# A change to a kernel

A Trainium2 kernel in raw Bass. Each change is traced through the code before it is run; then its result is given, and at the end why.

## The inputs

The reference program's inputs, by name, type and shape:

~~~text
x: float32 [3125, 256]
src: int32 [50000]
dst: int32 [50000]
L0_gnn_W1: float32 [3, 256, 256]
L0_gnn_b1: float32 [3, 256]
L0_gnn_W2: float32 [3, 256, 256]
L0_gnn_b2: float32 [3, 256]
L0_gnn_eps: float32 [3]
L0_gnn_gamma: float32 [3, 256]
L0_gnn_beta: float32 [3, 256]
L0_mix_w_qkv: float32 [256, 768]
L0_mix_b_qkv: float32 [768]
L0_mix_norm_g: float32 [256]
L0_mix_norm_b: float32 [256]
L0_mix_w_fc1: float32 [256, 768]
L0_mix_b_fc1: float32 [768]
L0_mix_w_fc2: float32 [768, 256]
L0_mix_b_fc2: float32 [256]
L0_ffn_router_w: float32 [8, 256]
L0_ffn_w1: float32 [8, 256, 256]
L0_ffn_b1: float32 [8, 256]
L0_ffn_w2: float32 [8, 256, 256]
L0_ffn_b2: float32 [8, 256]
~~~

## The kernel

This version passes the check below. Parts that the changes do not touch are left out, as marked.

~~~python
import concourse.bass as bass
from concourse import mybir
from contextlib import ExitStack
def pipelined(eng, steps, count, unroll=2, head=2):
    lag = max(l for l, _ in steps)
    start = -(-(lag + head) // unroll) * unroll
    end = count // unroll * unroll
    def peeled(i):
        for l, fn in steps:
            if 0 <= i - l < count:
                fn(i - l, (i - l) % unroll, (i - l) // unroll)
    if end - start < 2 * unroll:
        for i in range(count + lag):
            peeled(i)
        return
    for i in range(start):
        peeled(i)
    with eng.Fori(start // unroll, end // unroll) as turn:
        for u in range(unroll):
            for l, fn in steps:
                slot = (u - l) % unroll
                back = (u - l - slot) // unroll
                fn(turn * unroll + (u - l), slot, turn + back)
    for i in range(end, count + lag):
        peeled(i)
def graph_block_kernel(nc, x, src, dst, gW1, gb1, gW2, gb2, geps, ggamma, gbeta,
# ... lines 27 to 33 left out
    AX = mybir.AxisListType
    N, D = x.shape
    E = src.shape[0]
    L = gW1.shape[0]
    X = router_w.shape[0]
    F = w_fc1.shape[1]
    P = 125
    NT = N // P
    KD = D // 128
    KF = F // 128
    HD = 64
    ET = E // P
# ... lines 46 to 48 left out
    KW = 17
    WIN = 128 * KW
# ... lines 51 to 54 left out
    with ctx:
# ... lines 56 to 58 left out
        def sem(name):
            return ctx.enter_context(nc.semaphore(name))
        def sems(name, n=2):
            return [ctx.enter_context(nc.semaphore(f"{name}{i}")) for i in range(n)]
        ident = sb("ident", [128, 128])
        zT = sb("zT", [128, KD, N])
# ... lines 65 to 67 left out
        st = sb("st", [P, 2, 6])
        mv = sb("mv", [P, 2, 2])
        ve = sb("ve", [P, 2])
        rs = sb("rs", [P, 2])
        b1c = sb("b1c", [128, KD])
        sorted_ok = sb("sorted_ok", [1, 1])
        fast = sb("fast", [1, 1], i32)
        arena = sb("arena", [128, NT * NT * P // 2 + 1])
        work = sb("work", [128, 4864])
        def carve(area, at=0):
            where = [at]
            def take(parts, *shape, dt=fp32):
                n = 1
                for d in shape:
                    n *= d
                words = n if dt in (fp32, i32) else (n + 1) // 2
                v = area[0:parts, where[0]:where[0] + words]
                where[0] += words
                assert where[0] <= area.shape[1], (where, area.shape)
                if dt != fp32:
                    v = v.bitcast(dt)[:, 0:n]
                if len(shape) == 2:
                    v = v.rearrange("p (a b) -> p a b", a=shape[0])
                if len(shape) == 3:
                    v = v.rearrange("p (a b c) -> p a b c", a=shape[0], b=shape[1])
                return v
            return take
        table = arena[0:P, 0:NT * NT * P // 2 + 1].bitcast(fp16)[:, 0:NT * NT * P].rearrange(
            "p (j i d) -> p j i d", j=NT, i=NT)
        take = carve(work)
        tin = take(P, 2, D)
        xn = take(P, 2, D + 1)
        pre = take(P, 2, D)
        base = take(P, 2, D)
        res = take(P, 2, D)
        tTs = take(128, 2, KD, P)
        W1 = take(128, KD, D)
        W2 = take(128, KD, D)
        b2bc = take(P, D)
        gabc = take(P, D)
# ... lines 108 to 114 stand in the diff
        bqkv = take(1, 3 * D)
        bqcol = take(128, KD)
# ... lines 117 to 122 left out
        bf2 = take(P, D)
# ... lines 124 to 131 left out
        arec = take(128, KD)
        wqT = take(128, KD, D)
# ... lines 134 to 139 stand in the diff
        dst_next = take(P, 1, dt=i32)
        dst_nextf = take(P, 1)
        ones_col = take(P, ET)
        cmp_ = take(P, ET)
        cnt = take(P, NT)
        lo = take(1, NT + 1)
        span = take(1, NT)
        sflag = take(1, 4)
        start_f = take(1, NT)
        start_i = take(1, NT, dt=i32)
        wsrc = take(128, NT * KW, dt=i32)
        wdst = take(128, NT * KW, dt=i32)
# ... lines 152 to 157 left out
        take = carve(work)
# ... lines 159 to 175 left out
        take = carve(arena, (NT - 1) * NT * P // 2)
# ... lines 177 to 180 left out
        take = carve(arena)
# ... lines 182 to 188 left out
        take = carve(arena)
        tin3 = take(P, 2, D)
        gTe = take(128, 2, KD, P)
        tT = take(128, KD, N)
        acc = take(P, NT, D)
# ... lines 194 to 206 left out
        eb1 = take(128, X, KD)
# ... lines 208 to 214 stand in the diff
        s_hi, s_lo = sem("s_hi"), sem("s_lo")
        w_ld, w_pool, w_dve, w_pe, w_win = sem("w_ld"), sem("w_pool"), sem("w_dve"), sem("w_pe"), sem("w_win")
        b_oh, b_s2, b_s4, b_ov, b_rank, b_x = sem("b_oh"), sem("b_s2"), sem("b_s4"), sem("b_ov"), sem("b_rank"), sem("b_x")
        b_rk, b_or, b_v, b_vs, b_g, b_tab, b_ev = (sem("b_rk"), sem("b_or"), sem("b_v"), sem("b_vs"), sem("b_g"),
                                                   sem("b_tab"), sem("b_ev"))
        w_step, w_tri = sem("w_step"), sem("w_tri")
# ... lines 221 to 228 stand in the diff
        a_tab, a_iota, a_idx, a_oh, a_mm, a_add = (sem("a_tab"), sem("a_iota"), sem("a_idx"), sem("a_oh"),
                                                   sem("a_mm"), sem("a_add"))
        a_dst = sem("a_dst")
        a_row = sems("a_row")
        l_w, l_open = sem("l_w"), sem("l_open")
        l_ld = sems("l_ld"); l_st = sems("l_st")
        l_m1, l_re, l_m2, l_hb, l_pre = sem("l_m1"), sem("l_re"), sem("l_m2"), sem("l_hb"), sem("l_pre")
        l_bn, l_mv, l_ve, l_rs, l_nrm = sem("l_bn"), sem("l_mv"), sem("l_ve"), sem("l_rs"), sem("l_nrm")
        l_ga, l_be, l_h, l_hT, l_zT = sem("l_ga"), sem("l_be"), sem("l_h"), sem("l_hT"), sem("l_zT")
        e_w = sem("e_w")
        t_ld = sems("t_ld"); t_ld2 = sems("t_ld2")
        t_x2, t_bn, t_mv, t_ve, t_rs, t_t = (sem("t_x2"), sem("t_bn"), sem("t_mv"), sem("t_ve"), sem("t_rs"), sem("t_t"))
        t_acc, t_T, t_Ts, t_cp, t_lg, t_lgs = (sem("t_acc"), sem("t_T"), sem("t_Ts"), sem("t_cp"), sem("t_lg"), sem("t_lgs"))
        r_d, r_a, r_p = sem("r_d"), sem("r_a"), sem("r_p")
        c_sl, c_T, c_Ts, c_b, c_acc = sem("c_sl"), sem("c_T"), sem("c_Ts"), sem("c_b"), sem("c_acc")
        x_m1, x_g, x_m2, x_acc, x_out = sem("x_m1"), sem("x_g"), sem("x_m2"), sem("x_acc"), sem("x_out")
        past = {e.engine: sem(f"past_{n}") for n, e in (('sp', nc.sync), ('pe', nc.tensor), ('dve', nc.vector),
                                                        ('act', nc.scalar), ('pool', nc.gpsimd))}
# ... lines 247 to 252 stand in the diff
            return t[:, bass.ds(j, 1), :].rearrange("p a k -> p k a").broadcast_to([128, KW, NT])
# ... lines 254 to 263 stand in the diff
            sp.dma_start(bqcol[:, :], b_qkv[0:D].rearrange("(k p) -> p k", p=128)).then_inc(s_wld, 16)
# ... lines 265 to 269 left out
            sp.dma_start(bf2[:, :], b_fc2.rearrange("(a n) -> a n", a=1).broadcast_to([P, D])).then_inc(s_wld, 16)
# ... lines 271 to 302 stand in the diff
            sp.wait_ge(b_flag, 1)
            with sp.Fori(0, L) as l:
                sp.sem_inc(l_open, 1)
                sp.dma_start(W1[:, :, :], gW1[bass.ds(l, 1), :, :].rearrange("a (k p) n -> p (a k) n", p=128)).then_inc(l_w, 16)
                sp.dma_start(W2[:, :, :], gW2[bass.ds(l, 1), :, :].rearrange("a (k p) n -> p (a k) n", p=128)).then_inc(l_w, 16)
                sp.dma_start(b1c[:, :], gb1[bass.ds(l, 1), :].rearrange("a (k p) -> p (a k)", p=128)).then_inc(l_w, 16)
                sp.dma_start(b2bc[:, :], gb2[bass.ds(l, 1), :].broadcast_to([P, D])).then_inc(l_w, 16)
                sp.dma_start(gabc[:, :], ggamma[bass.ds(l, 1), :].broadcast_to([P, D])).then_inc(l_w, 16)
                sp.dma_start(bebc[:, :], gbeta[bass.ds(l, 1), :].broadcast_to([P, D])).then_inc(l_w, 16)
                def load_h(t, s, turn):
                    if not (isinstance(t, int) and t < 2):
                        sp.wait_ge(l_hb, l * NT + t - 1)
                    sp.dma_start(tin[:, s, :], h_dram[rows_of(t), :]).then_inc(l_ld[s], 16)
                def store_h(t, s, turn):
                    sp.wait_ge(l_h, l * NT + t + 1)
                    sp.dma_start(h_dram[rows_of(t), :], res[:, s, :]).then_inc(l_st[s], 16)
# ... lines 319 to 337 left out
            def load_t(t, s, turn):
                if not (isinstance(t, int) and t < 2):
                    sp.wait_ge(t_x2, t - 1)
                sp.dma_start(tin[:, s, :], h_dram[rows_of(t), :]).then_inc(t_ld[s], 16)
                sp.dma_start(tin3[:, s, :], acc_dram[rows_of(t), :]).then_inc(t_ld2[s], 16)
            pipelined(sp, [(0, load_t)], NT)
            def store_out(t, s, turn):
                sp.wait_ge(x_acc, X * (t + 1))
                sp.dma_start(out[rows_of(t), :], acc[:, bass.ds(t, 1), :].rearrange("p a d -> p (a d)")).then_inc(x_out, 16)
            pipelined(sp, [(0, store_out)], NT)
            sp.wait_ge(x_out, 16 * NT)
        @block.tensor
# ... lines 350 to 357 stand in the diff
                return isinstance(t, int) and t == NT - 1
            def norm_x(t, s, turn):
                pe.wait_ge(s_xn, t + 1)
                if not (isinstance(t, int) and t < 2):
                    pe.wait_ge(s_zT, t - 1)
                for k in range(KD):
                    i = nc.tensor.transpose(bank[s][:, k * P:(k + 1) * P], xn[:, s, k * 128:(k + 1) * 128], ident[0:P, 0:P])
                i.then_inc(s_xT, 1)
                for k in range(KD):
# ... lines 367 to 373 stand in the diff
            for k in range(KD):
                i = mm(bank[4][0:1, k * 128:(k + 1) * 128], lhsT=Gs[:, k, D:D + 1], rhs=ident[:, :], start=True, stop=True)
# ... lines 376 to 407 left out
            for m in range(KD):
                for a in range(KD):
                    mm(bank[m][:, a * 128:(a + 1) * 128], lhsT=wqT[:, a, m * 128:(m + 1) * 128], rhs=attnT[:, a, :],
                       start=True, stop=True)
            for a in range(KD):
                i = mm(bank[4][0:1, a * 128:(a + 1) * 128], lhsT=bqcol[:, a:a + 1], rhs=attnT[:, a, :], start=True, stop=True)
            i.then_inc(f_pe, 1)
# ... lines 415 to 427 stand in the diff
                    pe.wait_ge(m_pre, t)
                for k in range(KD):
                    i = mm(bank[2][0:P, 0:D], lhsT=tTs[:, s, k, :], rhs=Mw[:, k, :], start=(k == 0), stop=(k == KD - 1))
                i.then_inc(m_xf, 1)
            def mix_hT(t, s, turn):
                pe.wait_ge(m_hm, t + 1)
# ... lines 434 to 438 left out
            def mix_f1(t, s, turn):
# ... lines 440 to 442 left out
                for m in range(KF):
                    o = bank[4 + 2 * s + m // 4][:, m % 4 * P:(m % 4 + 1) * P]
                    for k in range(KD):
                        i = mm(o, lhsT=fc1[:, k, m * 128:(m + 1) * 128], rhs=hmT[:, s, k, :], start=(k == 0), stop=(k == KD - 1))
                i.then_inc(m_f1, 1)
            def mix_f2(t, s, turn):
                pe.wait_ge(m_g, t + 1)
                if not (isinstance(t, int) and t == 0):
                    pe.wait_ge(m_out, t)
# ... lines 452 to 458 stand in the diff
                if not (isinstance(j, int) and j < 2):
                    pe.wait_ge(b_x, j - 1)
                mm(bank[s][:, 0:KW * NT], lhsT=tri[:, :], rhs=OH[:, s, NT:], start=True, stop=False)
                for k in range(1, KW, 4):
                    i = mm(bank[s][:, k * NT:KW * NT], lhsT=ones16[:, :], rhs=S4[:, s, 0:(KW - k) * NT],
# ... lines 464 to 489 left out
            with pe.Fori(0, L) as l:
# ... lines 491 to 547 left out
                def h_T(t, s, turn):
                    pe.wait_ge(l_h, l * NT + t + 1)
                    if not (isinstance(t, int) and t < 2):
                        pe.wait_ge(l_zT, l * NT + t - 1)
                    for k in range(KD):
                        i = nc.tensor.transpose(bank[4 + s][:, k * P:(k + 1) * P], res[:, s, k * 128:(k + 1) * 128], ident[0:P, 0:P])
                    i.then_inc(l_hT, 1)
                pipelined(pe, [(7, h_T), (2, mlp2), (0, mlp1)], NT)
                pe.wait_ge(l_zT, (l + 1) * NT)
            pe.wait_ge(e_w, 16 * 9)
# ... lines 558 to 564 stand in the diff
            def tok_lg(t, s, turn):
                pe.wait_ge(t_Ts, t + 1)
                if not (isinstance(t, int) and t < 2):
                    pe.wait_ge(t_lgs, t - 1)
# ... lines 569 to 575 stand in the diff
                    pe.wait_ge(c_Ts, t - 1)
                nc.tensor.transpose(bank[4 + s][0:X, 0:P], cslot[:, s, :], ident[0:P, 0:P]).then_inc(c_T, 1)
            def cmb_b(t, s, turn):
                pe.wait_ge(c_Ts, t + 1)
# ... lines 580 to 586 stand in the diff
                s = e % 2
# ... lines 588 to 602 left out
            pipelined(pe, [(2, exp2), (0, exp1)], NT * X, unroll=X)
        @block.vector
        def _(dve):
            v = nc.vector
            v.memset(xn[:, :, D:D + 1], 1.0).then_inc(s_const, 1)
# ... lines 608 to 644 stand in the diff
            def norm(t, s, turn):
                dve.wait_ge(s_rs, t + 1)
                if not (isinstance(t, int) and t < 2):
# ... lines 648 to 659 stand in the diff
            i.then_inc(f_dve, 1)
# ... lines 661 to 680 left out
            v.tensor_scalar(amax[:, :], amax[:, :], -float(HD) ** -0.5, None, ALU.mult).then_inc(f_dve, 1)
# ... lines 682 to 691 left out
                v.tensor_copy(Mw[:, m, :], bank[m][:, 0:D])
# ... lines 693 to 703 stand in the diff
                dve.wait_ge(m_bn, t + 1)
                alone(dve)
                v.bn_aggr(mv[:, s, :], st[:, s, :]).then_inc(m_mv, 1)
            def mix_norm(t, s, turn):
                dve.wait_ge(m_rs, t + 1)
                if not (isinstance(t, int) and t < 2):
                    dve.wait_ge(m_hT, t - 1)
# ... lines 711 to 719 stand in the diff
            step(v.tensor_copy(wdf[:, :], wdst[:, :]))
            step(v.tensor_tensor(wdf[:, :], wdf[:, :], wbase[:, :], ALU.subtract))
            step(v.tensor_scalar(wt1[:, :], wdf[:, :], 0.0, None, ALU.is_ge))
            step(v.scalar_tensor_tensor(valid[:, :], wdf[:, :], float(P), wt1[:, :], ALU.is_lt, ALU.mult))
            step(v.tensor_scalar(wt1[:, :], wsf[:, :], 1.0 / P, -(0.5 - 0.5 / P), ALU.mult, ALU.add))
# ... lines 725 to 727 left out
            dve.wait_ge(m_out, NT)
            dve.wait_ge(m_st[0], 16 * (NT - NT // 2))
            dve.wait_ge(m_st[1], 16 * (NT // 2))
# ... lines 731 to 789 left out
            with dve.Fori(0, L) as l:
# ... lines 791 to 826 left out
                def pre_ln(t, s, turn):
# ... lines 828 to 831 left out
                    v.tensor_tensor(pre[:, s, :], bank[2 + s][0:P, 0:D], base[:, s, :], ALU.add).then_inc(l_pre, 1)
                def stats_ln(t, s, turn):
                    dve.wait_ge(l_pre, l * NT + t + 1)
                    v.bn_stats(st[:, s, :], pre[:, s, :]).then_inc(l_bn, 1)
                    dve.wait_ge(l_bn, l * NT + t + 1)
                    alone(dve)
                    v.bn_aggr(mv[:, s, :], st[:, s, :]).then_inc(l_mv, 1)
                def ln(t, s, turn):
# ... lines 840 to 842 left out
                    v.scalar_tensor_tensor(xn[:, s, 0:D], pre[:, s, :], mv[:, s, 0:1], gabc[:, :], ALU.subtract,
                                           ALU.mult).then_inc(l_nrm, 1)
                    dve.wait_ge(l_nrm, l * NT + t + 1)
                    v.scalar_tensor_tensor(xn[:, s, 0:D], xn[:, s, 0:D], rs[:, s:s + 1], bebc[:, :], ALU.mult,
                                           ALU.add).then_inc(l_be, 1)
# ... lines 848 to 856 stand in the diff
            def tok_n(t, s, turn):
                dve.wait_ge(t_rs, t + 1)
# ... lines 859 to 869 stand in the diff
                i.then_inc(r_d, 1)
# ... lines 871 to 898 left out
            v.tensor_tensor(comb[:, :, :], pr[:, :, :], wide(0), ALU.mult).then_inc(r_p, 1)
            def cmb_cp(t, s, turn):
                dve.wait_ge(c_T, t + 1)
# ... lines 902 to 914 stand in the diff
                s = e % 2
# ... lines 916 to 918 left out
                v.scalar_tensor_tensor(acc_of(n), bank[2 + s][0:P, 0:D],
                                       comb[:, bass.ds(n, 1), e:e + 1].rearrange("p a x -> p (a x)"),
                                       acc_of(n), ALU.mult, ALU.add).then_inc(x_acc, 1)
            pipelined(dve, [(0, exp_acc)], NT * X, unroll=X)
        @block.scalar
        def _(act):
            a = nc.scalar
            act.wait_ge(s_const, 5)
            def z0(t, s, turn):
                act.wait_ge(s_xT, t + 1)
                alone(act)
                a.activation(zT[:, :, rows_of(t)], bank[s][:, 0:KD * P].rearrange("p (k n) -> p k n", k=KD), ACT.Copy).then_inc(s_zT, 1)
            def high(t, s, turn):
# ... lines 932 to 938 stand in the diff
                    r = slice(hh * HD, (hh + 1) * HD)
                    i = a.activation(attn[r, b, r], bank[7][r, b * 128 + hh * HD:b * 128 + (hh + 1) * HD], ACT.Exp,
# ... lines 941 to 950 stand in the diff
                    act.wait_ge(m_f1, t - 1)
                a.activation(hmT[:, s, :, :], bank[1][:, 0:KD * P].rearrange("p (k n) -> p k n", k=KD), ACT.Copy).then_inc(m_hTs, 1)
            def mix_gelu(t, s, turn):
# ... lines 954 to 956 left out
                for m in range(KF):
# ... lines 958 to 964 stand in the diff
                    w = min(4, NT - 4 * g)
                    act.wait_ge(b_tab, j * NG + g + 1)
                    alone(act)
                    a.activation(table[:, bass.ds(j, 1), 4 * g:4 * g + w, :].rearrange("p a i d -> p (a i d)"),
                                 bank[4 + q][0:P, 0:w * P], ACT.Copy).then_inc(b_ev, 1)
            pipelined(act, [(0, evict)], NT)
            with act.Fori(0, L) as l:
# ... lines 972 to 979 left out
                def relu2(t, s, turn):
# ... lines 981 to 985 left out
                    a.activation(res[:, s, :], xn[:, s, 0:D], ACT.Relu).then_inc(l_h, 1)
                    act.wait_ge(l_h, l * NT + t + 1)
                    alone(act)
                    a.activation(part_of(t, 0), res[:, s, :], ACT.Copy).then_inc(l_hi, 1)
                def z_next(t, s, turn):
                    act.wait_ge(l_hT, l * NT + t + 1)
                    alone(act)
                    a.activation(zT[:, :, rows_of(t)], bank[4 + s][:, 0:KD * P].rearrange("p (k n) -> p k n", k=KD), ACT.Copy).then_inc(l_zT, 1)
                pipelined(act, [(8, z_next), (6, relu2), (1, relu1)], NT)
            def tok_Ts(t, s, turn):
# ... lines 996 to 1004 stand in the diff
            def exp_g(t, e, n):
# ... lines 1006 to 1014 left out
        def _(pool):
            g = nc.gpsimd
            g.memset(eps1[:, L:L + 1], 0.0).then_inc(s_eps, 1)
            g.memset(half[:, :], -0.5).then_inc(s_const, 1)
            g.memset(ones_row[:, :], 1.0)
            g.memset(ident[:, :], 0.0).then_inc(a_idx, 1)
# ... lines 1021 to 1024 left out
            def rsqrt(s, begin, mid, mid_n, end):
                alone(pool)
                g.tensor_scalar(ve[:, s:s + 1], mv[:, s, 1:2], EPS, None, ALU.add).then_inc(mid, 1)
                pool.wait_ge(mid, mid_n)
                g.tensor_tensor(rs[:, s:s + 1], ve[:, s:s + 1], half[0:P, :], ALU.pow).then_inc(end, 1)
            def norm_rs(t, s, turn):
                pool.wait_ge(s_mv, t + 1)
                rsqrt(s, s_mv, s_ve, t + 1, s_rs)
# ... lines 1033 to 1039 stand in the diff
                pool.wait_ge(m_ld[s], 16 * (turn + 1))
                if not (isinstance(t, int) and t < 2):
                    pool.wait_ge(m_pre, t - 1)
                g.tensor_tensor(base[:, s, :], tin[:, s, :], cbc[:, :], ALU.add).then_inc(m_xb, 1)
            def mix_rs(t, s, turn):
# ... lines 1045 to 1057 stand in the diff
            g.iota(iota1[:, :], pattern=[[1, 128]], base=1, channel_multiplier=0, allow_small_or_imprecise_dtypes=True)
            g.memset(OH[:, :, 0:NT], 0.0)
# ... lines 1060 to 1062 left out
            g.affine_select(out=tri[:, :], in_=tri[:, :], compare_op=ALU.is_gt, fill=0.0, base=0,
                            pattern=[[1, 128]], channel_multiplier=-1).then_inc(w_pool, 1)
            pool.wait_ge(w_pool, 3)
# ... lines 1066 to 1082 left out
            with pool.Fori(0, L) as l:
# ... lines 1084 to 1086 left out
                with pool.Else():
# ... lines 1088 to 1095 left out
                    for f in range(KD):
# ... lines 1097 to 1105 left out
                        if f:
                            pool.wait_ge(a_mm, (l * KD + f) * ET)
                        pipelined(pool, [(0, gather)], ET)
                pool.wait_ge(l_w, 96 * (l + 1))
                def hb(t, s, turn):
# ... lines 1111 to 1113 left out
                    g.tensor_tensor(base[:, s, :], tin[:, s, :], b2bc[:, :], ALU.add).then_inc(l_hb, 1)
# ... lines 1115 to 1117 left out
                def h_low(t, s, turn):
                    pool.wait_ge(l_hi, l * NT + t + 1)
                    alone(pool)
# ... lines 1121 to 1145 stand in the diff
                    pool.wait_ge(c_T, t - 1)
                alone(pool)
                g.tensor_copy(cslot[:, s, :], comb[:, bass.ds(t, 1), :].rearrange("p a x -> p (a x)")).then_inc(c_sl, 1)
            pipelined(pool, [(0, cmb_sl)], NT)
_INS = ['x', 'src', 'dst', 'L0_gnn_W1', 'L0_gnn_b1', 'L0_gnn_W2', 'L0_gnn_b2', 'L0_gnn_eps', 'L0_gnn_gamma',
# ... lines 1151 to 1172 left out
~~~

## The check

Each version is built for the chip and then run in the instruction-level simulator with its race detector on. The run must end, and the outputs must be finite and agree with the reference within bounds. A version can fail by a data race, a semaphore race, a deadlock, NaN or inf, wrong values, a read of memory that it has not written, or a refusal by the build. The simulator fills memory that was never written with NaN and refuses most reads of bytes that still belong to an earlier tile.

## Change 1, to the kernel above

~~~diff
--- before.py
+++ after.py
@@ -108,7 +108,6 @@
         bebc = take(P, D)
         take = carve(arena)
         ones_row = take(1, 128)
-        tin2 = take(P, 2, D)
         hmT = take(128, 2, KD, P)
         gT = take(128, 2, KF, P)
         wqkv = take(128, KD, 3 * D)
@@ -134,6 +133,8 @@
         Mw = take(128, KD, D)
         crow = take(1, D)
         cbc = take(P, D)
+        take = carve(arena, 13000)
+        x_all = take(P, NT, D)
         take = carve(arena, 20000)
         dst_all = take(P, ET, dt=i32)
         dst_allf = take(P, ET)
@@ -208,7 +209,7 @@
         eb2 = take(X, D)
         bank = [ctx.enter_context(nc.psum_tensor(f"bank{i}", [128, 512], fp32)) for i in range(8)]
         s_const, s_wld, s_eps = sem("s_const"), sem("s_wld"), sem("s_eps")
-        x_ld = sems("x_ld"); xn_st = sems("xn_st")
+        x_ld = sems("x_ld", 4); xn_st = sems("xn_st")
         s_bn, s_mv, s_ve, s_rs, s_xn = sem("s_bn"), sem("s_mv"), sem("s_ve"), sem("s_rs"), sem("s_xn")
         s_xT, s_zT, s_G = sem("s_xT"), sem("s_zT"), sem("s_G")
         f_pe, f_dve, f_act = sem("f_pe"), sem("f_dve"), sem("f_act")
@@ -221,8 +222,8 @@
         b_m, b_flag = sem("b_m"), sem("b_flag")
         d_mm = sem("d_mm")
         l_hi, l_lo = sem("l_hi"), sem("l_lo")
-        m_ld = sems("m_ld"); m_ldx = sems("m_ldx"); m_st = sems("m_st")
-        m_xT, m_xTs, m_xf, m_xb, m_pre = sem("m_xT"), sem("m_xTs"), sem("m_xf"), sem("m_xb"), sem("m_pre")
+        m_ld = sems("m_ld"); m_st = sems("m_st")
+        m_xTs, m_xf, m_xb, m_pre = sem("m_xTs"), sem("m_xf"), sem("m_xb"), sem("m_pre")
         m_bn, m_mv, m_ve, m_rs, m_hm = sem("m_bn"), sem("m_mv"), sem("m_ve"), sem("m_rs"), sem("m_hm")
         m_r1, m_res, m_hT, m_hTs, m_f1 = sem("m_r1"), sem("m_res"), sem("m_hT"), sem("m_hTs"), sem("m_f1")
         m_g, m_f2, m_out = sem("m_g"), sem("m_f2"), sem("m_out")
@@ -247,6 +248,10 @@
         x_t = x.rearrange("(t p) d -> t p d", p=P)
         def part_of(t, part):
             return Hs[:, bass.ds(t, 1), part, :].rearrange("p a d -> p (a d)")
+        def row_of(area, t):
+            return area[:, bass.ds(t, 1), :].rearrange("p a d -> p (a d)")
+        def acc_of(t):
+            return row_of(acc, t)
         def rows_of(t):
             return bass.ds(t * P, P)
         def over_tiles(t, j):
@@ -254,10 +259,15 @@
         block = ctx.enter_context(nc.Block())
         def alone(eng):
             eng.sem_inc(past[eng.engine], 1)
+        T_WIN = 10
         NW = 9
         NU = KD * NC
         @block.sync
         def _(sp):
+            x_at = 0
+            for n, (w, nth) in enumerate([(1, 0), (2, 1), (3, 2), (9, 3), (10, 3)]):
+                sp.dma_start(x_all[:, x_at:x_at + w, :], x[x_at * P:(x_at + w) * P, :].rearrange("(t p) d -> p t d", p=P)).then_inc(x_ld[nth], 16)
+                x_at += w
             sp.dma_start(eps1[:, 0:L], geps.rearrange("(a l) -> a l", a=1).broadcast_to([128, L])).then_inc(s_eps, 16)
             sp.dma_start(wqkv[:, :, :], w_qkv.rearrange("(k p) n -> p k n", p=128)).then_inc(s_wld, 16)
             sp.dma_start(bqkv[:, :], b_qkv.rearrange("(a n) -> a n", a=1)).then_inc(s_wld, 16)
@@ -271,32 +281,27 @@
             sp.dma_start(dst_all[:, :], dst.rearrange("(p t) -> p t", p=P)).then_inc(w_ld, 16)
             sp.wait_ge(w_pool, 1)
             sp.dma_start(dst_next[0:P - 1, :], dst[ET:E].rearrange("(p t) -> p t", t=ET)[:, 0:1]).then_inc(w_ld, 16)
-            def load_x(t, s, turn):
-                if not (isinstance(t, int) and t < 2):
-                    sp.wait_ge(s_xn, t - 1)
-                sp.dma_start(tin[:, s, :], x[rows_of(t), :]).then_inc(x_ld[s], 16)
             def store_xn(t, s, turn):
                 sp.wait_ge(s_xn, t + 1)
                 sp.dma_start(h_dram[rows_of(t), :], xn[:, s, 0:D]).then_inc(xn_st[s], 16)
-            pipelined(sp, [(0, load_x), (2, store_xn)], NT)
-            sp.wait_ge(w_dve, 3)
-            with sp.Fori(0, NT) as j:
-                at = sp.value_load(start_i[0:1, bass.ds(j, 1)], min_val=0, max_val=E - WIN)
-                sp.dma_start(wsrc[:, bass.ds(j * KW, KW)], src[bass.ds(at, WIN)].rearrange("(p k) -> p k", p=128)).then_inc(w_win, 16)
-                sp.dma_start(wdst[:, bass.ds(j * KW, KW)], dst[bass.ds(at, WIN)].rearrange("(p k) -> p k", p=128)).then_inc(w_win, 16)
+            pipelined(sp, [(0, store_xn)], NT)
             sp.wait_ge(xn_st[0], 16 * (NT - NT // 2))
             sp.wait_ge(xn_st[1], 16 * (NT // 2))
             def load_mix(t, s, turn):
                 if not (isinstance(t, int) and t < 2):
                     sp.wait_ge(m_xb, t - 1)
-                    sp.wait_ge(m_xT, t - 1)
-                    sp.wait_ge(m_res, t - 1)
                 sp.dma_start(tin[:, s, :], h_dram[rows_of(t), :]).then_inc(m_ld[s], 16)
-                sp.dma_start(tin2[:, s, :], x[rows_of(t), :]).then_inc(m_ldx[s], 16)
             def store_mix(t, s, turn):
                 sp.wait_ge(m_out, t + 1)
-                sp.dma_start(acc_dram[rows_of(t), :], pre[:, s, :]).then_inc(m_st[s], 16)
-            pipelined(sp, [(0, load_mix), (3, store_mix)], NT)
+                sp.dma_start(acc_dram[rows_of(t), :], res[:, s, :]).then_inc(m_st[s], 16)
+            def load_windows(t, s, turn):
+                if isinstance(t, int) and t == T_WIN:
+                    sp.wait_ge(w_dve, 3)
+                    with sp.Fori(0, NT) as j:
+                        at = sp.value_load(start_i[0:1, bass.ds(j, 1)], min_val=0, max_val=E - WIN)
+                        sp.dma_start(wsrc[:, bass.ds(j * KW, KW)], src[bass.ds(at, WIN)].rearrange("(p k) -> p k", p=128)).then_inc(w_win, 16)
+                        sp.dma_start(wdst[:, bass.ds(j * KW, KW)], dst[bass.ds(at, WIN)].rearrange("(p k) -> p k", p=128)).then_inc(w_win, 16)
+            pipelined(sp, [(11, store_mix), (3, load_windows), (0, load_mix)], NT)
             sp.wait_ge(m_st[0], 16 * (NT - NT // 2))
             sp.wait_ge(m_st[1], 16 * (NT // 2))
             sp.wait_ge(b_ev, NT * NG)
@@ -350,8 +355,6 @@
         def _(pe):
             mm = nc.tensor.matmul
             pe.wait_ge(s_const, 5)
-            pe.wait_ge(w_dve, 1)
-            mm(bank[4][0:1, 0:NT], lhsT=ones_col[:, 0:1], rhs=cnt[:, :], start=True, stop=True).then_inc(w_pe, 1)
             def first(t):
                 return isinstance(t, int) and t == 0
             def last(t):
@@ -367,7 +370,7 @@
                     i = mm(bank[2 + k][:, 0:D + 1], lhsT=xn[:, s, k * 128:(k + 1) * 128], rhs=xn[:, s, :],
                            start=first(t), stop=last(t))
                 i.then_inc(s_G, 1)
-            pipelined(pe, [(0, norm_x)], NT)
+            pipelined(pe, [(3, norm_x)], NT)
             pe.wait_ge(s_wld, 16 * NW)
             pe.wait_ge(s_zT, NT)
             pe.wait_ge(f_dve, 1)
@@ -415,13 +418,10 @@
             pe.wait_ge(f_dve, 9)
             mm(bank[6][0:P, 0:D], lhsT=ones_row[0:1, 0:P], rhs=crow[0:1, :], start=True, stop=True).then_inc(f_pe, 1)
             pe.wait_ge(f_dve, 10)
-            def mix_T(t, s, turn):
-                pe.wait_ge(m_ld[s], 16 * (turn + 1))
-                if not (isinstance(t, int) and t == 0):
-                    pe.wait_ge(m_xTs, t)
-                for k in range(KD):
-                    i = nc.tensor.transpose(bank[0][:, k * P:(k + 1) * P], tin[:, s, k * 128:(k + 1) * 128], ident[0:P, 0:P])
-                i.then_inc(m_xT, 1)
+            def mix_count(t, s, turn):
+                if isinstance(t, int) and t == T_WIN:
+                    pe.wait_ge(w_dve, 1)
+                    mm(bank[0][0:1, 0:NT], lhsT=ones_col[:, 0:1], rhs=cnt[:, :], start=True, stop=True).then_inc(w_pe, 1)
             def mix_xf(t, s, turn):
                 pe.wait_ge(m_xTs, t + 1)
                 if not (isinstance(t, int) and t == 0):
@@ -452,7 +452,7 @@
                 for k in range(KF):
                     i = mm(bank[3][0:P, 0:D], lhsT=gT[:, s, k, :], rhs=fc2[:, k, :], start=(k == 0), stop=(k == KF - 1))
                 i.then_inc(m_f2, 1)
-            pipelined(pe, [(0, mix_T), (0, mix_xf), (1, mix_hT), (1, mix_f1), (2, mix_f2)], NT)
+            pipelined(pe, [(10, mix_f2), (8, mix_f1), (6, mix_hT), (2, mix_xf), (2, mix_count)], NT)
             pe.wait_ge(m_out, NT)
             def rank(j, s, turn):
                 pe.wait_ge(b_s4, j + 1)
@@ -558,7 +558,7 @@
             def tok_T(t, s, turn):
                 pe.wait_ge(t_t, t + 1)
                 if not (isinstance(t, int) and t < 2):
-                    pe.wait_ge(t_Ts, t - 1)
+                    pe.wait_ge(t_cp, t - 1)
                 for k in range(KD):
                     i = nc.tensor.transpose(bank[s][:, k * P:(k + 1) * P], xn[:, s, k * 128:(k + 1) * 128], ident[0:P, 0:P])
                 i.then_inc(t_T, 1)
@@ -569,7 +569,7 @@
                 for k in range(KD):
                     i = mm(bank[2 + s][0:P, 0:X], lhsT=tTs[:, s, k, :], rhs=rwT[:, k, :], start=(k == 0), stop=(k == KD - 1))
                 i.then_inc(t_lg, 1)
-            pipelined(pe, [(0, tok_T), (1, tok_lg)], NT)
+            pipelined(pe, [(6, tok_lg), (4, tok_T)], NT)
             def cmb_T(t, s, turn):
                 pe.wait_ge(c_sl, t + 1)
                 if not (isinstance(t, int) and t < 2):
@@ -580,7 +580,7 @@
                 if not (isinstance(t, int) and t < 2):
                     pe.wait_ge(c_acc, t - 1)
                 mm(bank[6 + s][0:P, 0:D], lhsT=combT[:, s, :], rhs=eb2[:, :], start=True, stop=True).then_inc(c_b, 1)
-            pipelined(pe, [(0, cmb_T), (1, cmb_b)], NT)
+            pipelined(pe, [(3, cmb_b), (1, cmb_T)], NT)
             pe.wait_ge(e_w, 16 * 9)
             pe.wait_ge(t_cp, NT)
             def exp1(t, e, n):
@@ -608,37 +608,11 @@
             v.memset(grow[0:1, D:D + 1], float(N)).then_inc(s_const, 1)
             dve.wait_ge(s_eps, 17)
             v.tensor_scalar(eps1[:, :], eps1[:, :], 1.0, None, ALU.add).then_inc(s_const, 1)
-            n_w = [0]
-            def step(i):
-                n_w[0] += 1
-                i.then_inc(w_step, 1)
-                dve.wait_ge(w_step, n_w[0])
-            dve.wait_ge(w_ld, 32)
-            dve.wait_ge(w_pool, 2)
-            v.memset(ones_col[:, :], 1.0)
-            v.tensor_copy(dst_nextf[:, :], dst_next[:, :])
-            step(v.tensor_copy(dst_allf[:, :], dst_all[:, :]))
-            for j in range(1, NT):
-                step(v.scalar_tensor_tensor(cmp_[:, :], dst_allf[:, :], float(j * P), ones_col[:, :], ALU.is_lt, ALU.mult,
-                                            accum_out=cnt[:, j - 1:j]))
-            step(v.tensor_tensor(cmp_[:, 0:ET - 1], dst_allf[:, 0:ET - 1], dst_allf[:, 1:ET], ALU.is_gt))
-            step(v.tensor_tensor(cmp_[:, ET - 1:ET], dst_allf[:, ET - 1:ET], dst_nextf[:, :], ALU.is_gt))
-            v.reduce_sum(cnt[:, NT - 1:NT], cmp_[:, :], AX.X).then_inc(w_dve, 1)
-            dve.wait_ge(w_pe, 1)
-            step(v.memset(lo[0:1, 0:1], 0.0))
-            step(v.memset(lo[0:1, NT:NT + 1], float(E)))
-            step(v.tensor_copy(lo[0:1, 1:NT], bank[4][0:1, 0:NT - 1]))
-            step(v.tensor_copy(sflag[0:1, 0:1], bank[4][0:1, NT - 1:NT]))
-            step(v.tensor_scalar(start_f[0:1, :], lo[0:1, 0:NT], float(E - WIN), None, ALU.min))
-            step(v.tensor_copy(start_i[0:1, :], start_f[0:1, :]))
-            step(v.tensor_tensor(span[0:1, :], lo[0:1, 1:NT + 1], lo[0:1, 0:NT], ALU.subtract))
-            step(v.reduce_max(sflag[0:1, 1:2], span[0:1, :], AX.X))
-            step(v.tensor_scalar(sflag[0:1, 2:3], sflag[0:1, 1:2], float(WIN), None, ALU.is_le))
-            step(v.tensor_scalar(sflag[0:1, 3:4], sflag[0:1, 0:1], 0.5, None, ALU.is_lt))
-            v.tensor_tensor(sorted_ok[0:1, :], sflag[0:1, 2:3], sflag[0:1, 3:4], ALU.mult).then_inc(w_dve, 2)
             def stats(t, s, turn):
-                dve.wait_ge(x_ld[s], 16 * (turn + 1))
-                v.bn_stats(st[:, s, :], tin[:, s, :]).then_inc(s_bn, 1)
+                early = isinstance(t, int) and t < 6
+                dve.wait_ge(x_ld[(0 if t == 0 else 1 if t < 3 else 2) if early else 3], 16 if early else 32)
+                alone(dve)
+                v.bn_stats(st[:, s, :], row_of(x_all, t)).then_inc(s_bn, 1)
                 dve.wait_ge(s_bn, t + 1)
                 alone(dve)
                 v.bn_aggr(mv[:, s, :], st[:, s, :]).then_inc(s_mv, 1)
@@ -648,12 +622,13 @@
                     dve.wait_ge(s_G, t - 1)
                     dve.wait_ge(xn_st[s], 16 * turn)
                     dve.wait_ge(s_lo, t - 1)
-                v.tensor_scalar(xn[:, s, 0:D], tin[:, s, :], mv[:, s, 0:1], rs[:, s:s + 1], ALU.subtract, ALU.mult).then_inc(s_xn, 1)
+                alone(dve)
+                v.tensor_scalar(xn[:, s, 0:D], row_of(x_all, t), mv[:, s, 0:1], rs[:, s:s + 1], ALU.subtract, ALU.mult).then_inc(s_xn, 1)
             def low(t, s, turn):
                 dve.wait_ge(s_hi, t + 1)
                 v.tensor_tensor(part_of(t, 1), xn[:, s, 0:D], part_of(t, 0), ALU.subtract).then_inc(s_lo, 1)
             dve.wait_ge(s_const, 5)
-            pipelined(dve, [(0, stats), (1, norm), (2, low)], NT)
+            pipelined(dve, [(4, low), (2, norm), (0, stats)], NT)
             dve.wait_ge(s_G, NT)
             for k in range(KD):
                 i = v.tensor_copy(Gs[:, k, :], bank[2 + k][:, 0:D + 1])
@@ -693,11 +668,46 @@
             v.tensor_copy(crow[0:1, :], bank[4][0:1, 0:D]).then_inc(f_dve, 1)
             dve.wait_ge(f_pe, 8)
             v.tensor_copy(cbc[:, :], bank[6][0:P, 0:D]).then_inc(f_dve, 1)
+            n_w = [0]
+            def step(i):
+                n_w[0] += 1
+                i.then_inc(w_step, 1)
+                dve.wait_ge(w_step, n_w[0])
+            dve.wait_ge(w_ld, 32)
+            dve.wait_ge(w_pool, 2)
+            v.memset(ones_col[:, :], 1.0)
+            v.tensor_copy(dst_nextf[:, :], dst_next[:, :])
+            step(v.tensor_copy(dst_allf[:, :], dst_all[:, :]))
+            def below(t, s, turn):
+                if isinstance(t, int) and t < T_WIN:
+                    for j in range(1 + t * NT // T_WIN, 1 + (t + 1) * NT // T_WIN):
+                        if j < NT:
+                            step(v.scalar_tensor_tensor(cmp_[:, :], dst_allf[:, :], float(j * P), ones_col[:, :], ALU.is_lt,
+                                                        ALU.mult, accum_out=cnt[:, j - 1:j]))
+                if isinstance(t, int) and t == T_WIN:
+                    step(v.tensor_tensor(cmp_[:, 0:ET - 1], dst_allf[:, 0:ET - 1], dst_allf[:, 1:ET], ALU.is_gt))
+                    step(v.tensor_tensor(cmp_[:, ET - 1:ET], dst_allf[:, ET - 1:ET], dst_nextf[:, :], ALU.is_gt))
+                    v.reduce_sum(cnt[:, NT - 1:NT], cmp_[:, :], AX.X).then_inc(w_dve, 1)
+            def starts(t, s, turn):
+                if not (isinstance(t, int) and t == T_WIN):
+                    return
+                dve.wait_ge(w_pe, 1)
+                step(v.memset(lo[0:1, 0:1], 0.0))
+                step(v.memset(lo[0:1, NT:NT + 1], float(E)))
+                step(v.tensor_copy(lo[0:1, 1:NT], bank[0][0:1, 0:NT - 1]))
+                step(v.tensor_copy(sflag[0:1, 0:1], bank[0][0:1, NT - 1:NT]))
+                step(v.tensor_scalar(start_f[0:1, :], lo[0:1, 0:NT], float(E - WIN), None, ALU.min))
+                step(v.tensor_copy(start_i[0:1, :], start_f[0:1, :]))
+                step(v.tensor_tensor(span[0:1, :], lo[0:1, 1:NT + 1], lo[0:1, 0:NT], ALU.subtract))
+                step(v.reduce_max(sflag[0:1, 1:2], span[0:1, :], AX.X))
+                step(v.tensor_scalar(sflag[0:1, 2:3], sflag[0:1, 1:2], float(WIN), None, ALU.is_le))
+                step(v.tensor_scalar(sflag[0:1, 3:4], sflag[0:1, 0:1], 0.5, None, ALU.is_lt))
+                v.tensor_tensor(sorted_ok[0:1, :], sflag[0:1, 2:3], sflag[0:1, 3:4], ALU.mult).then_inc(w_dve, 2)
             def mix_pre(t, s, turn):
                 dve.wait_ge(m_xf, t + 1)
                 dve.wait_ge(m_xb, t + 1)
                 if not (isinstance(t, int) and t < 2):
-                    dve.wait_ge(m_st[s], 16 * turn)
+                    dve.wait_ge(m_res, t - 1)
                 v.tensor_tensor(pre[:, s, :], bank[2][0:P, 0:D], base[:, s, :], ALU.add).then_inc(m_pre, 1)
                 dve.wait_ge(m_pre, t + 1)
                 v.bn_stats(st[:, s, :], pre[:, s, :]).then_inc(m_bn, 1)
@@ -711,9 +721,11 @@
                 v.tensor_scalar(xn[:, s, 0:D], pre[:, s, :], mv[:, s, 0:1], rs[:, s:s + 1], ALU.subtract, ALU.mult).then_inc(m_hm, 1)
             def mix_out(t, s, turn):
                 dve.wait_ge(m_f2, t + 1)
-                dve.wait_ge(m_res, t + 1)
-                v.tensor_tensor(pre[:, s, :], bank[3][0:P, 0:D], res[:, s, :], ALU.add).then_inc(m_out, 1)
-            pipelined(dve, [(2, mix_out), (0, mix_pre), (0, mix_norm)], NT)
+                if not (isinstance(t, int) and t < 2):
+                    dve.wait_ge(m_st[s], 16 * turn)
+                alone(dve)
+                v.tensor_tensor(res[:, s, :], bank[3][0:P, 0:D], row_of(x_all, t), ALU.add).then_inc(m_out, 1)
+            pipelined(dve, [(11, mix_out), (5, mix_norm), (3, mix_pre), (3, starts), (2, below)], NT)
             W = NT * KW
             dve.wait_ge(w_win, 32 * NT)
             step(v.tensor_copy(wsf[:, :], wsrc[:, :]))
@@ -848,9 +860,15 @@
                 dve.wait_ge(a_add, (l + 1) * NU)
                 dve.wait_ge(l_w, 96 * (l + 1))
                 pipelined(dve, [(5, ln), (3, pre_ln), (3, stats_ln)], NT)
+            def x2(t, s, turn):
+                dve.wait_ge(t_ld[s], 16 * (turn + 1))
+                dve.wait_ge(t_ld2[s], 16 * (turn + 1))
+                alone(dve)
+                v.tensor_tensor(acc_of(t), tin[:, s, :], tin3[:, s, :], ALU.add).then_inc(t_x2, 1)
             def tok_st(t, s, turn):
                 dve.wait_ge(t_x2, t + 1)
-                v.bn_stats(st[:, s, :], pre[:, s, :]).then_inc(t_bn, 1)
+                alone(dve)
+                v.bn_stats(st[:, s, :], acc_of(t)).then_inc(t_bn, 1)
                 dve.wait_ge(t_bn, t + 1)
                 alone(dve)
                 v.bn_aggr(mv[:, s, :], st[:, s, :]).then_inc(t_mv, 1)
@@ -859,11 +877,13 @@
                 if not (isinstance(t, int) and t < 2):
                     dve.wait_ge(t_T, t - 1)
                     dve.wait_ge(t_acc, t - 1)
-                v.tensor_scalar(xn[:, s, 0:D], pre[:, s, :], mv[:, s, 0:1], rs[:, s:s + 1], ALU.subtract, ALU.mult).then_inc(t_t, 1)
+                alone(dve)
+                v.tensor_scalar(xn[:, s, 0:D], acc_of(t), mv[:, s, 0:1], rs[:, s:s + 1], ALU.subtract, ALU.mult).then_inc(t_t, 1)
             def tok_l(t, s, turn):
                 dve.wait_ge(t_lg, t + 1)
                 v.tensor_copy(lg[:, bass.ds(t, 1), :].rearrange("p a x -> p (a x)"), bank[2 + s][0:P, 0:X]).then_inc(t_lgs, 1)
-            pipelined(dve, [(0, tok_st), (1, tok_n), (3, tok_l)], NT)
+            dve.wait_ge(l_zT, L * NT)
+            pipelined(dve, [(7, tok_l), (3, tok_n), (0, x2), (0, tok_st)], NT)
             n_r = [2]
             def done(i):
                 n_r[0] += 1
@@ -902,13 +922,11 @@
                 if not (isinstance(t, int) and t < 2):
                     dve.wait_ge(c_b, t - 1)
                 v.tensor_copy(combT[:, s, :], bank[4 + s][0:X, 0:P]).then_inc(c_Ts, 1)
-            def acc_of(t):
-                return acc[:, bass.ds(t, 1), :].rearrange("p a d -> p (a d)")
             def cmb_acc(t, s, turn):
                 dve.wait_ge(c_b, t + 1)
                 v.tensor_tensor(acc_of(t), acc_of(t), bank[6 + s][0:P, 0:D], ALU.add).then_inc(c_acc, 1)
             dve.wait_ge(t_acc, NT)
-            pipelined(dve, [(0, cmb_cp), (1, cmb_acc)], NT)
+            pipelined(dve, [(4, cmb_acc), (2, cmb_cp)], NT)
             dve.wait_ge(c_acc, NT)
             dve.wait_ge(r_p, 1)
             def exp_acc(t, e, n):
@@ -932,7 +950,7 @@
                 act.wait_ge(s_xn, t + 1)
                 alone(act)
                 a.activation(part_of(t, 0), xn[:, s, 0:D], ACT.Copy).then_inc(s_hi, 1)
-            pipelined(act, [(0, high), (0, z0)], NT)
+            pipelined(act, [(4, z0), (3, high)], NT)
             act.wait_ge(f_dve, 6)
             for b in range(KD):
                 for hh in range(2):
@@ -941,10 +959,10 @@
                                      bias=amax[r, b:b + 1], scale=float(HD) ** -0.5, accum_out=asum[r, b:b + 1])
             i.then_inc(f_act, 1)
             def mix_xTs(t, s, turn):
-                act.wait_ge(m_xT, t + 1)
                 if not (isinstance(t, int) and t < 2):
                     act.wait_ge(m_xf, t - 1)
-                a.activation(tTs[:, s, :, :], bank[0][:, 0:KD * P].rearrange("p (k n) -> p k n", k=KD), ACT.Copy).then_inc(m_xTs, 1)
+                alone(act)
+                a.activation(tTs[:, s, :, :], zT[:, :, rows_of(t)], ACT.Copy).then_inc(m_xTs, 1)
             def mix_hTs(t, s, turn):
                 act.wait_ge(m_hT, t + 1)
                 if not (isinstance(t, int) and t < 2):
@@ -958,7 +976,8 @@
                     i = a.activation(gT[:, s, m, :], bank[4 + 2 * s + m // 4][:, m % 4 * P:(m % 4 + 1) * P], ACT.Gelu,
                                      bias=b1p[:, m:m + 1])
                 i.then_inc(m_g, 1)
-            pipelined(act, [(0, mix_xTs), (1, mix_hTs), (1, mix_gelu)], NT)
+            act.wait_ge(s_zT, NT)
+            pipelined(act, [(9, mix_gelu), (7, mix_hTs), (1, mix_xTs)], NT)
             def evict(j, s, turn):
                 for g in range(NG):
                     q = (s * NG + g) % 2
@@ -996,9 +1015,12 @@
                 act.wait_ge(t_T, t + 1)
                 if not (isinstance(t, int) and t < 2):
                     act.wait_ge(t_lg, t - 1)
-                    act.wait_ge(t_cp, t - 1)
-                a.activation(tTs[:, s, :, :], bank[s][:, 0:KD * P].rearrange("p (k n) -> p k n", k=KD), ACT.Copy).then_inc(t_Ts, 1)
-            pipelined(act, [(0, tok_Ts)], NT)
+                alone(act)
+                transposed = bank[s][:, 0:KD * P].rearrange("p (k n) -> p k n", k=KD)
+                a.activation(tTs[:, s, :, :], transposed, ACT.Copy).then_inc(t_Ts, 1)
+                a.activation(tT[:, :, rows_of(t)], transposed, ACT.Copy).then_inc(t_cp, 1)
+            act.wait_ge(l_zT, L * NT)
+            pipelined(act, [(5, tok_Ts)], NT)
             act.wait_ge(r_d, 5)
             a.activation(pr[:, :, :], lg[:, :, :], ACT.Exp).then_inc(r_a, 1)
             act.wait_ge(e_w, 16 * 9)
@@ -1033,7 +1055,7 @@
             g.memset(dst_next[:, :], N).then_inc(w_pool, 1)
             g.iota(wbase[:, :].rearrange("p (j k) -> p j k", k=KW), pattern=[[P, NT], [0, KW]], base=0, channel_multiplier=0,
                    allow_small_or_imprecise_dtypes=True).then_inc(w_pool, 1)
-            pipelined(pool, [(0, norm_rs)], NT)
+            pipelined(pool, [(1, norm_rs)], NT)
             pool.wait_ge(f_dve, 10)
             pool.wait_ge(s_wld, 16 * NW)
             def mix_xb(t, s, turn):
@@ -1045,13 +1067,15 @@
                 pool.wait_ge(m_mv, t + 1)
                 rsqrt(s, m_mv, m_ve, t + 1, m_rs)
             def mix_res(t, s, turn):
-                pool.wait_ge(m_ldx[s], 16 * (turn + 1))
-                if not (isinstance(t, int) and t < 2):
-                    pool.wait_ge(m_out, t - 1)
-                g.tensor_tensor(res[:, s, :], pre[:, s, :], bf2[:, :], ALU.add).then_inc(m_r1, 1)
+                pool.wait_ge(m_pre, t + 1)
+                alone(pool)
+                g.tensor_tensor(row_of(x_all, t), row_of(x_all, t), pre[:, s, :], ALU.add).then_inc(m_res, 1)
+            def mix_r1(t, s, turn):
+                alone(pool)
+                g.tensor_tensor(row_of(x_all, t), row_of(x_all, t), bf2[:, :], ALU.add).then_inc(m_r1, 1)
                 pool.wait_ge(m_r1, t + 1)
-                g.tensor_tensor(res[:, s, :], res[:, s, :], tin2[:, s, :], ALU.add).then_inc(m_res, 1)
-            pipelined(pool, [(0, mix_xb), (0, mix_rs), (0, mix_res)], NT)
+                alone(pool)
+            pipelined(pool, [(4, mix_rs), (4, mix_res), (0, mix_r1), (0, mix_xb)], NT)
             pool.wait_ge(w_dve, 4)
             g.iota(iota25[:, 0:NT], pattern=[[1, NT]], base=0, channel_multiplier=0, allow_small_or_imprecise_dtypes=True)
             g.iota(iota0[:, :], pattern=[[1, 128]], base=0, channel_multiplier=0, allow_small_or_imprecise_dtypes=True)
@@ -1121,25 +1145,14 @@
                     g.tensor_tensor(part_of(t, 1), res[:, s, :], part_of(t, 0), ALU.subtract).then_inc(l_lo, 1)
                 pipelined(pool, [(7, h_low), (4, ln_rs), (2, hb)], NT)
             pool.wait_ge(l_zT, L * NT)
-            def x2(t, s, turn):
-                pool.wait_ge(t_ld[s], 16 * (turn + 1))
-                pool.wait_ge(t_ld2[s], 16 * (turn + 1))
-                if not (isinstance(t, int) and t < 2):
-                    pool.wait_ge(t_acc, t - 1)
-                    pool.wait_ge(t_t, t - 1)
-                g.tensor_tensor(pre[:, s, :], tin[:, s, :], tin3[:, s, :], ALU.add).then_inc(t_x2, 1)
             def tok_rs(t, s, turn):
                 pool.wait_ge(t_mv, t + 1)
                 rsqrt(s, t_mv, t_ve, t + 1, t_rs)
             def tok_acc(t, s, turn):
                 pool.wait_ge(t_t, t + 1)
-                g.tensor_tensor(acc[:, bass.ds(t, 1), :].rearrange("p a d -> p (a d)"), pre[:, s, :], xn[:, s, 0:D],
-                                ALU.add).then_inc(t_acc, 1)
-            def tok_cp(t, s, turn):
-                pool.wait_ge(t_Ts, t + 1)
                 alone(pool)
-                g.tensor_copy(tT[:, :, rows_of(t)], tTs[:, s, :, :]).then_inc(t_cp, 1)
-            pipelined(pool, [(0, x2), (0, tok_rs), (1, tok_acc), (2, tok_cp)], NT)
+                g.tensor_tensor(acc_of(t), acc_of(t), xn[:, s, 0:D], ALU.add).then_inc(t_acc, 1)
+            pipelined(pool, [(4, tok_acc), (2, tok_rs)], NT)
             pool.wait_ge(r_p, 1)
             def cmb_sl(t, s, turn):
                 if not (isinstance(t, int) and t < 2):
~~~

### Trace

1. Hunks in order.
- Allocation: `tin2` removed; `x_all` [P, NT, D] is carved from `arena` at word 13000.
- Semaphores: `x_ld` grows to four; `m_ldx` and `m_xT` go.
- Helpers: `row_of`, `acc_of`, `T_WIN = 10`.
- SP: five bulk loads into `x_all`; the window loads become `load_windows` at lag 3; `store_mix` at lag 11 stores `res`.
- PE: the early count matmul into bank 4 goes; `norm_x` gets lag 3; `mix_T` goes; `mix_count` (lag 2, bank 0, `w_pe`) joins a pipeline with lags 10, 8, 6, 2, 2; `tok_T` waits on `t_cp`; the tok and cmb stages are relagged.
- DVE: the dst counting moves into `below` and `starts`; `stats`, `norm` and `mix_out` use `x_all`; `x2` arrives, writing `acc`.
- ACT: `mix_xTs` reads `zT`; `tok_Ts` also writes `tT`; relags.
- Pool: `mix_res` and `mix_r1` update `x_all` in place; `x2` and `tok_cp` leave.

2. Sizes. The load widths 1+2+3+9+10 sum to 25, and `x_at` tiles x exactly, so NT = 25. The Gram results in `bank[2 + k]`, with bank 4 free, fit KD = 2 and D = 256. `x_all` then takes 25·256 = 6400 words, 13000 to 19400, below the area at 20000. Whether the carve from word 0 ends below 13000 depends on lines 117-122 and 124-131, which are left out, so the total cannot be formed.

3. `x_ld`. Do the waits match? The stats pipeline has lag 4, so start = ceil(6/2)·2 = 6 and t = 0..5 are Python ints. t = 0 waits `x_ld[0]` 16, t = 1, 2 wait `x_ld[1]` 16, t = 3..5 wait `x_ld[2]` 16. Loop trips and t = 24 wait `x_ld[3]` 32, the full sum of its two DMAs. The Trainium skill's DMA page says only the full count means all data landed; 32 is that full count.

4. Norm phase on DVE: tick i runs low(i-4), norm(i-2), stats(i). Does norm(t) wait on something behind it? It needs `s_lo` ≥ t-1, which is low(t-2), issued earlier in the same tick t+2. low(t) needs high(t), which needs only `s_xn`. On ACT, high(t) at tick t+3 follows z0(t-1), which needs norm_x(t-1) and so xn(t-1), already available. For `mv[s]`, norm(t-2) waits `s_rs`, hence Pool has read `mv`, before bn_aggr(t) writes. The chain has no cycle.

5. `norm_x` with lag 3: start = ceil(5/2)·2 = 6, ticks 0..5 give int t = 0..2, the loop gives 3..20, and the tail gives int 21..24. So `first(t)` and `last(t)` hit 0 and 24.

6. Mix phase, the stages that act only at a Python int t equal to 10. `pipelined` computes `start = -(-(lag + head) // unroll) * unroll`, where lag is the largest in that engine's own list, and passes ints only for ticks below start or from end = 24 onward. Does tick 10 + l fall in the peeled part on each engine?
- DVE, lag 11: -(13)//2 = -7, so start = 14. `below` at lag 2 reaches t = 10 at tick 12; `starts` at lag 3 reaches it at tick 13. Both are peeled.
- SP, lag 11: start = 14. `load_windows` reaches t = 10 at tick 13, peeled.
- PE, list `[(10, mix_f2), (8, mix_f1), (6, mix_hT), (2, mix_xf), (2, mix_count)]`, lag 10: -(12)//2 = -6, so start = 12. `mix_count` reaches t = 10 at tick 12.

7. PE tick 12 by hand. `range(start)` covers ticks 0..11, giving `mix_count` t = 0..9. Since end - start = 24 - 12 = 12 ≥ 4, the loop is emitted as `eng.Fori(6, 12)`. Tick 12 is turn 6, u = 0, and the call is `fn(turn * unroll + (0 - 2), ...)`, with t an expression of the loop register. `isinstance(t, int)` is false, so nothing is emitted. The tail, ticks 24..34, gives int t = 22 and up, bounded by `0 <= i - l < count`, never 10. So the matmul with `.then_inc(w_pe, 1)` is never emitted.

8. Can `w_pe` rise another way? The old count matmul that incremented it before `norm_x` is removed, and the printed code holds no other increment. An unprinted PE line after the mix cannot rescue it: PE stands there at `pe.wait_ge(m_out, NT)`, which needs DVE to finish the mix. Lines 376-407 precede the mix and are not shown; nothing visible suggests that they touch `w_pe`.

9. The consequence on DVE. At tick 12 `below(10)` raises `w_dve` to 1, with nobody waiting for it. At tick 13 DVE runs mix_out(2), mix_norm(8), mix_pre(10), then `starts(10)`: `dve.wait_ge(w_pe, 1)` with the semaphore at 0. DVE stays there. `w_dve` never reaches 3, so SP stands at `sp.wait_ge(w_dve, 3)`; PE runs out of `m_out`, Pool and ACT follow.

10. Is tick 13 reachable? Pool's tick order is rs(i-4), res(i-4), r1(i), xb(i). mix_xb(t) needs mix_pre(t-2), which needs mix_res(t-4), earlier in Pool's order. mix_norm(t-2) precedes mix_pre(t) at DVE tick t+3, so `mv` is free. mix_xTs(t) needs `m_xf` of t-2 only. Nothing blocks sooner. mix_r1's in-place write to `x_all` follows `pool.wait_ge(f_dve, 10)`, after the norm reads.

11. Remaining places, briefly. mix_pre(t) waits `m_res` ≥ t-1, which protects `pre` from Pool's reads. mix_out's `res[s]` waits for its store, `m_st[s]` 16·turn. `mix_xTs` reads `zT` after `s_zT` NT. In the token phase `tok_T` waits for `t_cp` of t-2, which follows both ACT reads of the bank; `x2` waits for both loads and `l_zT`. The token-phase places lie past the stall.

12. Weighing. The missing `mix_count` is fixed at build time by 12 < 12 being false, so the stall happens on every schedule. The only rival is an unseen overlap of `x_all` with the lower arena, which would show earlier but cannot be established. The forecast is a deadlock: DVE waiting for ever on `w_pe`.

Verdict before the run: it deadlocks (chance of passing: 3 in 100).

### Result

The version failed with a data race.

~~~text
RaceCondition: Single-core race (core 0)
WRITE(work) without proper synchronization with prior op READ(work) which is DVE instruction #144, but this WRITE is only synchronized with DVE instructions through #143.
Prior Instruction I-3649 : DVE TensorScalarPtr wait:S[m_rs]>=1 out=[dt.float32@work_set+512:[[4864, 125], [1, 256]]] in=[dt.float32@work_set+1026:[[4864, 125], [1, 256]], dt.float32@mv_set:[[4, 125], [1, 1]], dt.float32@rs_set:[[2, 125], [1, 1]]] op0=AluOpType.subtract reverse0=False op1=AluOpType.mult reverse1=False apply_transpose=False is_tensor_scalar_addr=False is_scalar_tensor_tensor=False is_tensor_tensor_scan=False negate_second_output=False  update:S[m_hm]++1
Current Instruction I-3653 : DVE TensorTensor wait:S[m_res]>=1 out=[dt.float32@work_set+1026:[[4864, 125], [1, 256]]] in=[dt.float32@bank2_set:[[512, 125], [1, 256]], dt.float32@work_set+1538:[[4864, 125], [1, 256]]] op=AluOpType.add  update:S[m_pre]++1
~~~

## Trying a fix

The message names `mix_norm(0)`, DVE #144 (I-3649), reading `pre` slot 0 (`work` word 1026), and `mix_pre(2)`, I-3653, overwriting it while synchronized only through #143. At DVE tick 5 they are neighbours. Change 1 replaced the `m_st` wait, which implied `m_hm`, with `m_res`, which covers Pool alone; `m_hm` must be awaited. The same slip: `mix_out` lost its `m_res` wait; `mix_res(24)` follows `mix_rs(24)` on Pool, so `mix_out(24)` is unordered against it. Token lags are wrong too: `tok_st(t + 2)` refills `mv[s]` at tick t + 2, before `tok_n(t)` at t + 3; lag 1 restores distance 2. Steps 6 to 9's missing `mix_count(10)` is also real; `head=3` peels tick 12 and keeps the stage order.

~~~diff
--- before.py
+++ after.py
@@ -453,5 +453,5 @@
                     i = mm(bank[3][0:P, 0:D], lhsT=gT[:, s, k, :], rhs=fc2[:, k, :], start=(k == 0), stop=(k == KF - 1))
                 i.then_inc(m_f2, 1)
-            pipelined(pe, [(10, mix_f2), (8, mix_f1), (6, mix_hT), (2, mix_xf), (2, mix_count)], NT)
+            pipelined(pe, [(10, mix_f2), (8, mix_f1), (6, mix_hT), (2, mix_xf), (2, mix_count)], NT, head=3)
             pe.wait_ge(m_out, NT)
             def rank(j, s, turn):
@@ -709,4 +709,5 @@
                 if not (isinstance(t, int) and t < 2):
                     dve.wait_ge(m_res, t - 1)
+                    dve.wait_ge(m_hm, t - 1)
                 v.tensor_tensor(pre[:, s, :], bank[2][0:P, 0:D], base[:, s, :], ALU.add).then_inc(m_pre, 1)
                 dve.wait_ge(m_pre, t + 1)
@@ -722,4 +723,5 @@
             def mix_out(t, s, turn):
                 dve.wait_ge(m_f2, t + 1)
+                dve.wait_ge(m_res, t + 1)
                 if not (isinstance(t, int) and t < 2):
                     dve.wait_ge(m_st[s], 16 * turn)
@@ -884,5 +886,5 @@
                 v.tensor_copy(lg[:, bass.ds(t, 1), :].rearrange("p a x -> p (a x)"), bank[2 + s][0:P, 0:X]).then_inc(t_lgs, 1)
             dve.wait_ge(l_zT, L * NT)
-            pipelined(dve, [(7, tok_l), (3, tok_n), (0, x2), (0, tok_st)], NT)
+            pipelined(dve, [(7, tok_l), (3, tok_n), (1, tok_st), (0, x2)], NT)
             n_r = [2]
             def done(i):
~~~

`mix_norm(t-2)` is issued before `mix_pre(t)`, so the `m_hm` wait closes the race without a cycle; `mix_res(t)` needs only `m_pre`, so its wait is safe too. PE start becomes 14, and tick 12 emits the count matmul after DVE can reach `below(10)`. Token `mv` is read before its refill. The remaining risk is an ordering in left-out lines or an overlap of `x_all` with the lower arena. A pass is likelier than not. Chance of passing: 77 in 100.

The patched version passed the check.

The run confirms the four hunks together: no race, no deadlock, right values; the version was not run on a chip. The patch cures the fault. The `m_res`, `head=3` and token-lag hunks were not tested alone, so none is proven needed by a run. It gives up a little: PE ticks 12 and 13 are emitted outside the loop, and `tok_st` runs one tick later. `mix_out` needs its new wait for tile 24 alone.

## Why change 1 failed

The deciding rule is the race detector's: an overwrite by a DVE instruction needs a wait or an explicit drain that reaches the earlier reader's completion, also when that reader is a DVE instruction. Before the change the store's wait gave it, through `m_out`, `m_f2` and PE's `pe.wait_ge(m_hm, t + 1)`.

A second rule governs the token stages, which stand in one engine's list: with two slots of `mv`, the last reader of a slot may trail the stage that fills it by no more than two ticks, and at exactly two the reader must be listed first. A third governs the count: a stage that acts at one Python int needs its tick peeled in its own engine's list.

Harm on a chip from the reported race is unclear. The Trainium skill's VectorE page measures stale same-engine reads after writes, not an overwrite of an operand still being read. The token order is different: `tok_n(t)` is issued after the refill of its `mv` slot, so it would take another tile's mean on a chip as well.

The trace in hindsight. Step 11 fell short: "mix_pre(t) waits `m_res` ≥ t-1, which protects `pre` from Pool's reads". That is true, but `pre` has another reader, DVE's own `mix_norm`, and the removed `m_st` wait was not listed with what it covered. Step 10's "mix_norm(t-2) precedes mix_pre(t) at DVE tick t+3, so `mv` is free" holds for `mv`, because `bn_aggr` comes after a wait on `m_bn` for an instruction issued behind `mix_norm(t-2)`. The same order does not free `pre`, which the first instruction of `mix_pre(t)` overwrites before any such wait. The `m_hm` increment of `mix_norm(t-2)`, with no DVE wait reaching it before that overwrite, directly or through another engine, was the gap.

The deadlock in steps 6 to 9 follows from the code, but no run shows it, because the race at DVE tick 5 precedes the stall at tick 13. Step 12's "The only rival is an unseen overlap" was therefore false: the race is a rival, and it comes first.

Step 11 also passed over `mix_out` reading `row_of(x_all, t)`. For most tiles a later `mix_pre` has waited far enough on `m_res`, and tile 23 is reached through the `m_rs` wait of `mix_norm(24)`; tile 24 has neither. Its look at the token phase covered `tok_T` and `x2` but not the distance between `tok_st` and `tok_n`. The patched version mends both; no run showed either fault.

To carry over. When a change replaces a wait in front of an overwrite, list every reader of the slot, the writing engine's own earlier instruction included, and find the wait that reaches each one's completion. When it moves stages, compare their distance in ticks with the number of slots.
